# A change to a kernel

A Trainium2 kernel in raw Bass. Each change is traced through the code before it is run; then its result is given, and at the end why.

## The inputs

From the reference program:

~~~python
kernel_name = 'mk_gnn_resnorm_d2_gnn_r32_3a46ba'
~~~

The reference program's inputs, by name, type and shape:

~~~text
x: float32 [50000, 160]
src: int32 [25000]
dst: int32 [25000]
edge_attr_16: float32 [25000, 16]
edge_attr_4: float32 [25000, 4]
edge_attr_64: float32 [25000, 64]
node_vec1: float32 [50000, 1]
L0_gnn_lin1_ws: float32 [64, 64]
L0_gnn_lin1_wv: float32 [32, 32]
L0_gnn_fc_w1: float32 [64, 64]
L0_gnn_fc_w2: float32 [64, 224]
L0_gnn_sc_ws: float32 [64, 96]
L0_gnn_sc_wv: float32 [32, 32]
L0_gnn_lin2_ws: float32 [96, 96]
L0_gnn_lin2_wv: float32 [128, 32]
L1_gnn_Wfc1: float32 [16, 64]
L1_gnn_Wfc2: float32 [64, 192]
L1_gnn_Wsc0: float32 [64, 64]
L1_gnn_Wsc1: float32 [32, 32]
L1_gnn_Wl1_0: float32 [64, 64]
L1_gnn_Wl1_1: float32 [32, 32]
L1_gnn_Wl2_s: float32 [96, 64]
L1_gnn_Wl2_v: float32 [96, 32]
L1_gnn_Wa: float32 [96, 1]
~~~

## The kernel

This version passes the check below. Parts that the changes do not touch are left out, as marked.

~~~python
import math
import numpy as np
import concourse.bass as bass
from concourse import mybir
from contextlib import ExitStack
F32 = mybir.dt.float32
I32 = mybir.dt.int32
ALU = mybir.AluOpType
ACT = mybir.ActivationFunctionType
P = 128
N, E = 50000, 25000
S, V = 64, 32
D = S + 3 * V
M = S + 2 * V
PAIR = 2 * P
NP = -(-E // PAIR)
T = 4
GROUP = T * P
NG = -(-N // GROUP)
N_PAD = NG * GROUP
# ... lines 21 to 32 stand in the diff
PLACE, at_ = {}, 0
for name_, cols_ in PACK:
    PLACE[name_] = slice(at_, at_ + cols_)
    at_ += cols_
PACKED = at_
def wait_count(eng, sem, n):
    if not isinstance(n, int) or n > 0:
        eng.wait_ge(sem, n)
def run_stages(eng, base, count, depth, stages, unroll=4):
    assert (count - depth) % unroll == 0
    for k in range(base, base + depth):
        for lag, f in stages:
            if k - lag >= base:
                f(k - lag, k - lag - base, (k - lag) % unroll)
    with eng.Fori(base + depth, base + count - unroll + 1, unroll) as i:
        for r in range(unroll):
            for lag, f in stages:
                f(i + (r - lag), i + (r - lag - base), (base + depth + r - lag) % unroll)
    for k in range(base + count, base + count + depth):
# ... lines 52 to 57 stand in the diff
    return per * len(range(turn, n, 4))
RING = 8
def program(nc, A, out):
    ctx = ExitStack()
    with ctx:
        def sb(name, shape, dt=F32):
            return ctx.enter_context(nc.sbuf_tensor(name, shape, dt))
        def two(name, shape, dt=F32):
            return [sb(f"{name}{u}", shape, dt) for u in range(2)] * (RING // 2)
        def four(name, shape, dt=F32):
            return [sb(f"{name}{u}", shape, dt) for u in range(4)] * (RING // 4)
        def eight(name, shape, dt=F32):
            return [sb(f"{name}{u}", shape, dt) for u in range(RING)]
        def sem(name):
            return ctx.enter_context(nc.semaphore(name))
        def sem4(name):
            return [sem(f"{name}{u}") for u in range(4)] * (RING // 4)
# ... lines 75 to 80 stand in the diff
        def packed(name, rows=P):
            return weights[0:rows, PLACE[name]]
        fc1 = [packed("fc1_0"), packed("fc1_1", 32)]
        fc2 = [packed(f"fc2_{l}") for l in range(2)]
# ... lines 85 to 91 left out
        zeros = sb("zeros", [P, 16 * 192])
# ... lines 93 to 102 left out
        a_all = sb("a_all", [P, NG, T])
# ... lines 104 to 109 left out
        hidT = two("hidT", [P, P])
# ... lines 111 to 116 left out
        same1 = four("same1", [P, PAIR])
        sums = four("sums", [P, 2, 192])
        prod = two("prod", [P, 2, 3 * V])
        crossA = two("crossA", [P, 2, 3 * V])
        crossB = two("crossB", [P, 2, 3 * V])
        dot = two("dot", [P, 2, V])
# ... lines 123 to 133 stand in the diff
        res = eight("res", [P, T, D])
        stats2 = [sb(f"stats{h}", [P, 2, T, 6]) for h in range(RING // 2)]
        stats = [stats2[u // 2][:, u % 2, :, :] for u in range(RING)]
        mean2, apart, squares, apart2, var_in, var4, neg_mean2, half_rstd = [
            sb(n, [P, 2 * T]) for n in ("mean2", "apart", "squares", "apart2", "var_in", "var4", "neg_mean2", "half_rstd")]
        rstd2 = [sb(f"rstd{h}", [P, 2 * T]) for h in range(RING // 2)]
        shift2 = [sb(f"shift{h}", [P, 2 * T]) for h in range(RING // 2)]
# ... lines 141 to 147 stand in the diff
        ps = ctx.enter_context(nc.psum_tensor("ps", [P, 8 * 512], F32))
        def bank(b, n=512):
            return ps[:, b * 512:b * 512 + n]
# ... lines 151 to 170 stand in the diff
        s_scaled = sem("weights_scaled")
        s_pconst = sem("pool_constants_made")
        s_step = sem("constants_step")
        s_zero = [sem(f"table{l}_zeroed") for l in range(2)]
        s_src = sem("src_loaded")
        s_attr = sem4("attr_loaded")
        s_drow = sem4("dst_row_loaded")
        s_gather = [sem(f"rows_gathered{u}") for u in range(RING)]
        s_scat = sem4("sums_scattered")
        s_sptick = sem("sp_waited")
        s_atick = sem("act_waited")
        s_dtick = sem("dve_waited")
        s_xz = sem("z_gathered_together")
# ... lines 184 to 205 left out
        s_later = sem("later_edges_marked")
        s_stepd = sem("step_to_spare_row")
        s_row = sem("table_rows_ready")
        s_sum = sem("pair_summed")
        s_sumsb = sem("pair_sums_copied")
# ... lines 211 to 220 stand in the diff
        s_res = sem("residual_ready")
        s_bn = sem("stats_ready")
        s_p1, s_p2, s_p3 = [sem(f"variance_step{n}") for n in range(3)]
# ... lines 224 to 226 left out
        s_store = sem4("y_stored")
        s_q1 = sem("count_step1")
        s_q2 = sem("count_step2")
        s_q3 = sem("count_step3")
        s_q4 = sem("count_step4")
        s_q5 = sem("factor_ready")
        i96 = 1 / math.sqrt(96.0)
        scales = [
            (fc1[0][:, :], 1 / 8), (fc1[1][:, :], 1 / 4),
# ... lines 236 to 241 stand in the diff
        for l in range(2):
            SG = LAYERS[l]["SG"]
            v32 = 1 / math.sqrt(32.0)
            scales += [(lin1_m[l][:, 0:S], 1 / 8), (lin1_m[l][:, S:M], v32), (lin1_z[l][:, :], v32),
# ... lines 246 to 248 left out
        def _(sp):
            sp.dma_start(src_all[:, :], A["src_col"]).then_inc(s_src, 16)
            sp.dma_start(weights[:, :], A["weights"]).then_inc(s_w, 16)
            sp.dma_start(dst_all[:, :], A["dst_col"]).then_inc(s_all, 16)
            sp.dma_start(attr_all[:, :, :].rearrange("p a b -> p (a b)"), A["attr6"]).then_inc(s_all, 16)
            sp.dma_start(a_all[:, :, :].rearrange("p g t -> p (g t)"), A["a_node"]).then_inc(s_all, 16)
            for l in range(2):
                base = l * NP
                def load_attr(j, m, u):
                    wait_count(sp, s_hid, j - 3)
                    R2 = 2 * LAYERS[l]["R"]
                    sp.dma_start(attrT[u][0:R2, :], A[f"attrT{l}"][bass.ds(m, 1)].rearrange("a k e -> k (a e)")).then_inc(s_attr[u], 16)
                def load_dst_row(j, m, u):
                    wait_count(sp, s_same, j - 3)
                    sp.dma_start(dst_row[u][:, :], A["dst_row"][bass.ds(m, 1), :].partition_broadcast(P)).then_inc(s_drow[u], 16)
                def clear_table0(j, m, u):
                    if isinstance(m, int) and m == 3:
                        sp.wait_ge(s_fill, 1)
                        W0 = LAYERS[0]["ROW"]
                        for k in range(25):
                            n = min(2048, ROWS - k * 2048)
                            sp.dma_start(table[0][k * 2048:k * 2048 + n, :].rearrange("(p r) c -> p (r c)", p=P),
                                         zeros[:, 0:n // P * W0]).then_inc(s_zero[0], 16)
# ... lines 272 to 293 stand in the diff
                if l == 0:
                    run_stages(sp, 0, NG, 10, [(0, load_turned), (2, load_table)], RING)
                    sp.dma_start(table[1][N_PAD:ROWS, :].rearrange("(p t) c -> p (t c)", p=P),
# ... lines 297 to 304 stand in the diff
        def _(pool):
            nc.gpsimd.memset(ident[:, :], 0.0)
            nc.gpsimd.memset(earlier[:, :], 1.0)
            nc.gpsimd.memset(minus_half[:, :], -0.5)
            nc.gpsimd.iota(spare_i[:, :, :], pattern=[[0, NP], [P, 2]], base=N_PAD, channel_multiplier=1).then_inc(s_step, 1)
            pool.wait_ge(s_step, 1)
            nc.gpsimd.affine_select(out=ident[:, :], in_=ident[:, :], compare_op=ALU.not_equal, fill=1.0,
                                    base=0, pattern=[[-1, P]], channel_multiplier=1)
            nc.gpsimd.affine_select(out=earlier[:, P:PAIR], in_=earlier[:, P:PAIR], compare_op=ALU.is_gt, fill=0.0,
                                    base=0, pattern=[[-1, P]], channel_multiplier=1)
            nc.gpsimd.tensor_copy(spare_row[:, :, :], spare_i[:, :, :]).then_inc(s_pconst, 1)
            for l in range(2):
                rows, width = (A["x_rows"], D + 1) if l == 0 else (x1_rows, D)
                def gather(j):
# ... lines 319 to 321 left out
                    for t in range(2):
                        at = (j - l * NP) * 2 + t
                        pool.indirect_dma_start(
                            out=xg[j % RING][:, t, 0:width], out_offset=None, in_=rows,
                            in_offset=bass.IndirectOffsetOnAxis(ap=src_all[:, at:at + 1], axis=0)).then_inc(s_gather[j % RING], 16)
                def scatter(j):
                    pool.wait_ge(s_sumsb, j + 1)
                    if l == 0:
                        pool.wait_ge(s_row, j + 1)
                    if j > 0:
                        pool.wait_ge(s_scat[(j - 1) % 4], landed(j - 1, (j - 1) % 4, 4, 32))
                    if j == l * NP:
                        pool.wait_ge(s_zero[l], 16 * (25 if l == 0 else NG + 1))
                    W = LAYERS[l]["ROW"]
                    for t in range(2):
                        at = (j - l * NP) * 2 + t
                        pool.indirect_dma_start(
                            out=table[l], out_offset=bass.IndirectOffsetOnAxis(ap=row_all[:, at:at + 1], axis=0),
                            in_=sums[j % 4][:, t, 0:W], in_offset=None, compute_op=ALU.add).then_inc(s_scat[j % 4], 16)
                if l == 0:
                    pool.wait_ge(s_src, 16)
                else:
                    for u in range(4):
                        pool.wait_ge(s_store[u], stored(NG, u))
# ... lines 346 to 350 left out
                def powers(g, m, u):
# ... lines 352 to 355 left out
                    tt, ts = nc.gpsimd.tensor_tensor, nc.gpsimd.tensor_scalar
# ... lines 357 to 360 left out
                    tt(mean2[:, :], st[:, :, 1], st[:, :, 4], ALU.add).then_inc(s_p1, 2)
                    pool.wait_ge(s_p1, g + 1)
                    tt(apart2[:, :], apart[:, :], apart[:, :], ALU.mult)
                    ts(var_in[:, :], squares[:, :], 4.0 / D, 4.0 * EPS, ALU.mult, ALU.add).then_inc(s_p2, 2)
                    ts(neg_mean2[:, :], mean2[:, :], -1.0, None, ALU.mult)
                    pool.wait_ge(s_p2, g + 1)
                    tt(var4[:, :], var_in[:, :], apart2[:, :], ALU.add).then_inc(s_p3, 2)
                    pool.wait_ge(s_p3, g + 1)
                    tt(half_rstd[:, :], var4[:, :], minus_half[:, :], ALU.pow).then_inc(s_rstd, 2)
                    pool.wait_ge(s_rstd, g + 1)
# ... lines 371 to 385 stand in the diff
                    nc.gpsimd.tensor_tensor(gate[u][:, :, :], gate[u][:, :, :], a, ALU.mult).then_inc(s_scgate, 1)
# ... lines 387 to 393 stand in the diff
            pe.wait_ge(s_scaled, 1)
            pe.wait_ge(s_pconst, 1)
            for l in range(2):
                L = LAYERS[l]
                SO, R2 = L["SO"], 2 * L["R"]
                def turn_x(j, m, u):
                    pe.wait_ge(s_gather[u], landed(j, u, RING, 32))
                    pe.wait_ge(s_xz, j + 1)
# ... lines 402 to 404 left out
                    turn(xgT_ps[0:2 * V, 2, :], xz[u][:, :, :], ident[:, :]).then_inc(s_xgT, 1)
                def hidden(j, m, u):
                    pe.wait_ge(s_attr[u], landed(j, u % 4, 4))
                    wait_count(pe, s_hidsb, j)
                    mm(hidT_ps, fc1[l][0:R2, :], attrT[u][0:R2, :], start=True, stop=True).then_inc(s_hid, 1)
                def first_map(j, m, u):
                    pe.wait_ge(s_xgTsb, j + 1)
                    wait_count(pe, s_hs, j)
                    pe.wait_ge(s_hidsb, j + 1)
                    for t in range(2):
                        mm(h_ps[:, t, 0:M], xgT[u][:, t, :], lin1_m[l][:, :], start=True, stop=True)
# ... lines 416 to 424 stand in the diff
                    wait_count(pe, s_midTsb, j)
                    for c in range(2):
                        for t in range(2):
                            last = turn(midT_ps[:, 2 * c + t, :], mid[u][:, t, c * P:(c + 1) * P], ident[:, :])
                    if L["cross"]:
                        for t in range(2):
                            last = turn(midT_ps[0:96, 4 + t, :], mid[u][:, t, 256:352], ident[:, :])
                    last.then_inc(s_midT, 1)
                def second_map(j, m, u):
# ... lines 434 to 436 left out
                    for t in range(2):
                        mm(o_ps[l][:, t, 0:SO + V], midT[u][:, t, :], mapA[l][:, :], start=t == 0, stop=not L["cross"],
                           skip_group_check=True)
                        last = mm(o_ps[l][:, t, SO + V:SO + 4 * V], midT[u][:, 2 + t, :], mapB[l][:, :], start=False,
                                  stop=not L["cross"], skip_group_check=True)
                        if L["cross"]:
                            last = mm(o_ps[l][:, t, SO:SO + 3 * V], midT[u][0:96, 4 + t, :], mapC[:, :], start=False,
                                      stop=True, skip_group_check=True)
                    last.then_inc(s_o, 1)
                def sum_pair(j, m, u):
                    pe.wait_ge(s_ms, j + 1)
                    pe.wait_ge(s_mv, j + 1)
                    pe.wait_ge(s_same, j + 1)
                    wait_count(pe, s_sumsb, j)
# ... lines 451 to 460 stand in the diff
                    for b in range(2):
                        last = mm(o[:, b, :, z:z + V], zT[u][:, :], w_z[:, b * 2 * V:(b + 1) * 2 * V], start=True, stop=True)
# ... lines 463 to 506 stand in the diff
            for l in range(2):
                L = LAYERS[l]
                SO, W = L["SO"], L["ROW"]
                def copy_h(j, m, u):
# ... lines 511 to 515 left out
                    copy(hs[u][:, :, D:D + 2 * V], h_ps[:, :, S:S + 2 * V]).then_inc(s_hs, 1)
                def hidden_act(j, m, u):
                    act.wait_ge(s_hid, j + 1)
                    wait_count(act, s_wd, j - 1)
                    nc.scalar.activation(hidT[u][:, :], hidT_ps, ACT.Silu).then_inc(s_hidsb, 1)
                def copy_z(j, m, u):
                    act.wait_ge(s_gather[u], landed(j, u, RING, 32))
                    wait_count(act, s_xgT, j - 1)
                    copy(xz[u][:, :, :], xg[u][:, :, M:D]).then_inc(s_xz, 1)
                def copy_xT(j, m, u):
# ... lines 526 to 528 left out
                    copy(xgT[u][0:2 * V, 2, :], xgT_ps[0:2 * V, 2, :]).then_inc(s_xgTsb, 1)
                def copy_message(j, m, u):
                    act.wait_ge(s_o, j + 1)
                    wait_count(act, s_sum, j - 1)
                    copy(msg[l][u][:, :, 0:SO], o_ps[l][:, :, 0:SO]).then_inc(s_ms, 1)
                def copy_midT(j, m, u):
                    act.wait_ge(s_midT, j + 1)
                    wait_count(act, s_o, j - 1)
                    last = copy(midT[u][:, 0:4, :], midT_ps[:, 0:4, :])
                    if L["cross"]:
                        last = copy(midT[u][0:96, 4:6, :], midT_ps[0:96, 4:6, :])
                    last.then_inc(s_midTsb, 1)
                def copy_sums(j, m, u):
# ... lines 542 to 565 stand in the diff
                    for t in range(T):
                        last = nc.scalar.activation(y[u][:, t, :], res[u][:, t, :], ACT.Identity,
                                                    scale=rstd[u][:, t:t + 1], bias=shift[u][:, t:t + 1])
                    last.then_inc(s_y, 1)
                def store(g, m, u):
                    act.wait_ge(s_y, g + 1)
                    act.sem_inc(s_atick, 1)
# ... lines 573 to 579 stand in the diff
            nc.vector.memset(zeros[:, :], 0.0).then_inc(s_fill, 1)
            for u in range(2):
                nc.vector.memset(msg[1][u][:, :, 161:162], 1.0)
            dve.wait_ge(s_w, 16)
            for w, f in scales:
                last = nc.vector.tensor_scalar(w, w, f, None, ALU.mult)
            last.then_inc(s_scaled, 1)
# ... lines 587 to 590 left out
            tt(to_spare[:, :], spare_row[:, :, :].rearrange("p j t -> p (j t)"), dst_f[:, :], ALU.subtract).then_inc(s_tsp, 1)
            dve.wait_ge(s_tsp, 1)
            def planes(ap):
                return ap.rearrange("p t (i c) -> p t i c", c=V)
            for l in range(2):
                L = LAYERS[l]
                SO = L["SO"]
                def scale_attr(j, m, u):
                    dve.wait_ge(s_gather[u], landed(j, u, RING, 32))
                    at = bass.ds(m * 2, 2)
                    a = xg[u][:, :, D:D + 1].to_broadcast([P, 2, 6])
                    tt(ea_all[:, at, :], attr_all[:, at, :], a, ALU.mult).then_inc(s_ea, 1)
                def products(j, m, u):
# ... lines 604 to 613 left out
                    tt(planes(prod[u][:, :, :]), hv[:, :, 0:3, :], comp(1), ALU.mult).then_inc(s_prod, 1)
# ... lines 615 to 618 left out
                    last = tt(dot[u][:, :, :], prod[u][:, :, 0:V], prod[u][:, :, V:2 * V], ALU.add)
                    last.then_inc(s_dot1, 1)
# ... lines 621 to 626 left out
                    if L["cross"]:
                        tt(crossA[u][:, :, :], crossA[u][:, :, :], crossB[u][:, :, :], ALU.subtract).then_inc(s_cross, 1)
# ... lines 629 to 632 left out
                    last = tt(o[:, :, S:S + V], dot[u][:, :, :], w[:, :, 160:192], ALU.mult)
                    if L["cross"]:
                        dve.wait_ge(s_cross, j + 1)
                        last = tt(planes(o[:, :, 256:352]), planes(crossA[u][:, :, :]),
                                  w[:, :, 192:224].unsqueeze(2).to_broadcast([P, 2, 3, V]), ALU.mult)
                    last.then_inc(s_mid, 1)
                def message_vectors(j, m, u):
# ... lines 640 to 643 left out
                    tt(planes(pe1[u][:, :, :]), p32, e1, ALU.mult).then_inc(s_pe1, 1)
                def message_sum(j, m, u):
                    dve.wait_ge(s_pe1, j + 1)
                    tt(msg[l][u][:, :, SO:SO + 3 * V], pe1[u][:, :, :], o_ps[l][:, :, SO:SO + 3 * V], ALU.add).then_inc(s_mv, 1)
                def compare(j, m, u):
                    dve.wait_ge(s_drow[u], landed(j, u % 4, 4))
# ... lines 650 to 654 left out
                def mark_later(j, m, u):
                    dve.wait_ge(s_same, j + 1)
                    dve.sem_inc(s_dtick, 1)
# ... lines 658 to 660 left out
                    ttr(out=junk[:, P:], in0=same1[u][:, :], in1=earlier[:, :], scale=1.0, scalar=0.0,
                        op0=ALU.mult, op1=ALU.max, accum_out=is_later[u][:, 1:2]).then_inc(s_later, 1)
                def step_rows(j, m, u):
                    dve.wait_ge(s_later, j + 1)
                    tt(step[u][:, :], is_later[u][:, :], to_spare[:, bass.ds(m * 2, 2)], ALU.mult).then_inc(s_stepd, 1)
                def choose_rows(j, m, u):
# ... lines 667 to 710 stand in the diff
                    wait_count(dve, s_shift, g - 6 - u % 2)
                    for t in range(T):
# ... lines 713 to 721 stand in the diff
        at = PLACE[name].start + col
        w[row:row + block.shape[0], at:at + block.shape[1]] = block
    for l, (w1, w2, l1s, l1v, scs, scv) in enumerate([
            ("L0_gnn_fc_w1", "L0_gnn_fc_w2", "L0_gnn_lin1_ws", "L0_gnn_lin1_wv", "L0_gnn_sc_ws", "L0_gnn_sc_wv"),
            ("L1_gnn_Wfc1", "L1_gnn_Wfc2", "L1_gnn_Wl1_0", "L1_gnn_Wl1_1", "L1_gnn_Wsc0", "L1_gnn_Wsc1")]):
# ... lines 727 to 733 stand in the diff
            put(f"lin1_m{l}", S + c * V, S + c * V, g[l1v])
            put(f"self_m{l}", S + c * V, SG + c * V, g[scv])
            put(f"lin1_z{l}", c * V, c * V, g[l1v])
        for t in range(T):
            put(f"self_z{l}", t * V, t * V, g[scv])
# ... lines 739 to 748 left out
def kernel(**inputs):
# ... lines 750 to 756 left out
    turned = padded.reshape(NG, P, T, D).transpose(0, 3, 2, 1).reshape(NG, D, GROUP)
    a_node = np.zeros(N_PAD, a.dtype)
    a_node[:N] = a[:, 0]
    def edges(v, fill=0):
        p = np.full((NP * PAIR,) + v.shape[1:], fill, v.dtype)
        p[:E] = v
        return p.reshape((NP, 2, P) + v.shape[1:])
    src, dst = edges(g["src"]), edges(g["dst"], N)
# ... lines 765 to 771 stand in the diff
        "dst_col": dst.transpose(2, 0, 1).reshape(P, NP * 2),
        "dst_row": dst.reshape(NP, PAIR),
        "attr6": attr.transpose(2, 0, 1, 3).reshape(P, NP * 12),
        "attrT0": edges(g["edge_attr_64"]).transpose(0, 1, 3, 2).reshape(NP, 128, P),
        "attrT1": edges(g["edge_attr_16"]).transpose(0, 1, 3, 2).reshape(NP, 32, P),
# ... lines 777 to 786 left out
~~~

## The check

Each version is built for the chip and then run in the instruction-level simulator with its race detector on. The run must end, and the outputs must be finite and agree with the reference within bounds. A version can fail by a data race, a semaphore race, a deadlock, NaN or inf, wrong values, a read of memory that it has not written, or a refusal by the build. The simulator fills memory that was never written with NaN and refuses most reads of bytes that still belong to an earlier tile. The race detector takes semaphore waits and drains, with what follows from them, as order. Queue order serves between TensorE's matmuls and transposes, except in the row-tile case below; on another engine it does not order a compute instruction's write after an earlier compute instruction's read, whatever the distance. It also counts as data races, when nothing orders them, two engines on one PSUM bank and 32-partition quadrant, reads included; two matmuls from different row tiles of one tiling mode into one bank and quadrant; and two Pool instructions in which different Q7 cores both read or both write the same 16 partitions, the cores being counted from each operand's start partition. A wait on an engine's compute instruction covers its earlier compute instructions. Most reads of SBUF or PSUM bytes last written under another tensor's name are refused, padding included.

## Change 1, to the kernel above

~~~diff
--- before.py
+++ after.py
@@ -21,12 +21,12 @@
 ROWS = N_PAD + PAIR
 H = 64
 EPS = 1e-5
-WARM = [6, 6]
+WARM = 6
 LAYERS = [
     dict(R=64, W=224, SO=96, SG=96, ROW=192, cross=True),
     dict(R=16, W=192, SO=65, SG=64, ROW=162, cross=False),
 ]
-PACK = [("fc1_0", 2 * H), ("fc1_1", 2 * H), ("fc2_0", 224), ("fc2_1", 192),
+PACK = [("fc1_0", 2 * H), ("fc1_1", 2 * H), ("fc2_0", 224), ("fc2_1", 384),
         ("lin1_m0", M), ("lin1_m1", M), ("lin1_z0", 2 * V), ("lin1_z1", 2 * V),
         ("mapA0", 128), ("mapA1", 97), ("mapB0", 96), ("mapB1", 96), ("mapC", 96),
         ("self_m0", 160), ("self_m1", 128), ("self_z0", 128), ("self_z1", 128)]
@@ -52,6 +52,8 @@
         for lag, f in stages:
             if k - lag < base + count:
                 f(k - lag, k - lag - base, (k - lag) % unroll)
+def first_of(u):
+    return NG + (u - NG) % 4
 def landed(j, turn, ring, per=16):
     return (j - turn) * (per // ring) + per
 def stored(n, turn, per=16):
@@ -75,6 +77,7 @@
         def dram(name, shape):
             return nc.dram_tensor(name, shape, F32, kind="Internal").ap()
         x1_rows = dram("x1_rows", (N_PAD, D))
+        base_rows = dram("base_rows", (N_PAD, D))
         table = [dram(f"table{l}", (ROWS, LAYERS[l]["ROW"])) for l in range(2)]
         ident = sb("ident", [P, P])
         weights = sb("weights", [P, PACKED])
@@ -123,11 +126,11 @@
         is_later = two("is_later", [P, 2])
         step = two("step", [P, 2])
         junk = sb("junk", [P, 3 * P])
-        xzT = four("xzT", [P, GROUP + P])
-        xT = [w[0:M, 0:GROUP] for w in xzT]
-        zT = [w[0:T * V, GROUP:GROUP + P] for w in xzT]
-        x1g = four("x1g", [P, T, D])
+        xT = four("xT", [M, GROUP])
+        zT = four("zT", [T * V, P])
+        x1g = eight("x1g", [P, T, D])
         x1z = two("x1z", [P, T, V])
+        z1T = four("z1T", [2 * V, 2, P])
         tab2 = [sb(f"tab{h}", [P, 2, T * 192]) for h in range(RING // 2)]
         tab = [tab2[u // 2][:, u % 2, :].rearrange("p (t c) -> p t c", t=T) for u in range(RING)]
         gate = two("gate", [P, T, 96])
@@ -141,7 +144,7 @@
         rstd = [rstd2[u // 2][:, u % 2 * T:(u % 2 + 1) * T] for u in range(RING)]
         shift = [shift2[u // 2][:, u % 2 * T:(u % 2 + 1) * T] for u in range(RING)]
         y = four("y", [P, T, D])
-        small = two("small", [P, T, 4])
+        small2 = [sb(f"small{h}", [P, 4, 2, T]) for h in range(RING // 2)]
         W1 = LAYERS[1]["ROW"]
         tab1_2 = [w[:, :, 0:T * W1].rearrange("p g (t c) -> p g t c", c=W1) for w in tab2]
         tab1 = [tab1_2[u // 2][:, u % 2, :, :] for u in range(RING)]
@@ -151,20 +154,19 @@
         xgT_ps = bank(0, 384).rearrange("p (k e) -> p k e", k=3)
         hidT_ps = bank(1)[:, 384:512]
         h_ps = bank(1, 2 * D).rearrange("p (t c) -> p t c", t=2)
-        w_ps = [ps[:, 1024:2048].rearrange("p (t c) -> p t c", t=2)[:, :, 0:L["W"]] for L in LAYERS]
+        w_ps = [ps[:, 1024:2048].rearrange("p (t c) -> p t c", t=2)[:, :, 0:LAYERS[0]["W"]],
+                bank(2, 2 * LAYERS[1]["W"]).rearrange("p (t c) -> p t c", t=2)]
         midT_ps = bank(4, 768).rearrange("p (k e) -> p k e", k=6)
         o_ps = [bank(6, 2 * (L["SO"] + 128)).rearrange("p (t c) -> p t c", t=2) for L in LAYERS]
         sum_ps = [bank(7, 2 * L["ROW"]).rearrange("p (t c) -> p t c", t=2) for L in LAYERS]
-        def rows_of(b, n):
-            return ps[:, b * 512:(b + 2) * 512].rearrange("p (t c) -> p t c", t=T)[:, :, 0:n]
-        n0_ps = [rows_of(2 * u, 192) for u in range(2)]
-        x0_ps = [rows_of(4 + 2 * u, D) for u in range(2)]
-        x1T_ps = [bank(2 * u) for u in range(2)]
-        z1T_ps = [bank(2 * u + 1, P) for u in range(2)]
-        n1_ps = [ps[:, (2 + u) * 1024:(3 + u) * 1024].rearrange("p (b c) -> p b c", b=2)[:, :, 0:2 * D]
+        n0_ps = [ps[:, u * 1024:(u + 1) * 1024].rearrange("p (b c) -> p b c", b=2)[:, :, 0:384]
                  .rearrange("p b (t c) -> p b t c", t=2) for u in range(2)]
-        n0_ps, x0_ps, x1T_ps, z1T_ps, n1_ps = [
-            b * (RING // 2) for b in (n0_ps, x0_ps, x1T_ps, z1T_ps, n1_ps)]
+        x0_ps = [bank(4 + 2 * u).rearrange("p (t c) -> p t c", t=T) for u in range(2)]
+        z0_ps = [bank(5 + 2 * u, T * V).rearrange("p (t c) -> p t c", t=T) for u in range(2)]
+        x1T_ps = bank(5, 2 * P)
+        z1T_ps = bank(5)[0:2 * V, 2 * P:3 * P]
+        n1_ps = bank(3, 2 * D).rearrange("p (t c) -> p t c", t=2)
+        n0_ps, x0_ps, z0_ps = [b * (RING // 2) for b in (n0_ps, x0_ps, z0_ps)]
         s_w = sem("weights_loaded")
         s_all = sem("edge_arrays_loaded")
         s_fill = sem("weights_cleared")
@@ -211,10 +213,15 @@
         s_nxT = sem4("turned_x_loaded")
         s_nx = sem4("node_inputs_loaded")
         s_z1 = sem("self_connection_added")
+        s_x1z = sem("z_of_x1_together")
+        s_n1 = sem("self_connection_done_layer1")
+        s_bstore = sem4("base_stored")
+        s_base = sem4("base_loaded")
         s_nT = sem("nodes_turned")
         s_nTsb = sem("nodes_turned_copied")
         s_np = sem("self_connection_done")
         s_xb = sem("x_turned_back")
+        s_added = sem("table_row_added")
         s_scgate = sem("gates_scaled")
         s_gate = sem("gates_ready")
         s_f = sem("gated_ready")
@@ -236,6 +243,7 @@
             (fc2[0][:, 0:160], 1 / 8), (fc2[0][:, 160:192], 1 / 8 / math.sqrt(3.0)),
             (fc2[0][:, 192:224], 1 / 8 / math.sqrt(2.0)),
             (fc2[1][:, 0:160], 1 / 8), (fc2[1][:, 160:192], 1 / 8 / math.sqrt(3.0)),
+            (fc2[1][:, 192:352], 1 / 8), (fc2[1][:, 352:384], 1 / 8 / math.sqrt(3.0)),
             (mapA[0][:, 0:96], i96 / 4), (mapA[0][:, 96:128], 1 / math.sqrt(128.0) / 4),
             (mapB[0][:, :], 1 / math.sqrt(128.0) / 4), (mapC[:, :], 1 / math.sqrt(128.0) / 4),
             (mapA[1][:, :], i96), (mapB[1][:, :], i96)]
@@ -272,22 +280,38 @@
                 def clear_table1(j, m, u):
                     sp.dma_start(table[1][bass.ds(m * GROUP, GROUP), :].rearrange("(p t) c -> p (t c)", t=T),
                                  zeros[:, 0:T * LAYERS[1]["ROW"]]).then_inc(s_zero[1], 16)
+                def load_x1(g, m, u):
+                    v = u % 4
+                    wait_count(sp, s_bstore[v], landed(g - 4, first_of(v), 4))
+                    sp.sem_inc(s_sptick, 1)
+                    sp.dma_start(x1g[v][:, :, :].rearrange("p t c -> p (t c)"),
+                                 x1_rows[bass.ds(m * GROUP, GROUP), :].rearrange("(p t) c -> p (t c)", t=T)).then_inc(s_nxT[v], 32)
+                def store_base(g, m, u):
+                    v = u % 4
+                    sp.wait_ge(s_z1, 2 * (g + 1 - NG))
+                    sp.dma_start(base_rows[bass.ds(m * GROUP, GROUP), :].rearrange("(p t) c -> p (t c)", t=T),
+                                 x1g[v][:, :, :].rearrange("p t c -> p (t c)")).then_inc(s_bstore[v], 16)
                 assert NP == NG
-                run_stages(sp, base, NP, 10, [(0, load_attr), (0, load_dst_row)] + [(0, clear_table0), (4, clear_table1)] * (l == 0), RING)
+                if l == 1:
+                    for u in range(4):
+                        sp.wait_ge(s_store[u], stored(NG, u))
+                run_stages(sp, base, NP, 10, [(0, load_attr), (0, load_dst_row)] +
+                           ([(0, clear_table0), (4, clear_table1)] if l == 0 else [(4, store_base), (0, load_x1)]), RING)
                 W = LAYERS[l]["ROW"]
                 def load_turned(g, m, u):
                     wait_count(sp, s_xb, g - 3)
-                    sp.dma_start(xzT[u][:, :], A["xzT"][bass.ds(m, 1)].rearrange("a k n -> k (a n)")).then_inc(s_nxT[u], 32)
-                def load_x1(g, m, u):
-                    wait_count(sp, s_z1, g - 3 - NG)
+                    sp.dma_start(xT[u][:, :], A["xT"][bass.ds(m, 1)].rearrange("a k n -> k (a n)")).then_inc(s_nxT[u], 16)
+                    sp.dma_start(zT[u][:, :], A["zT"][bass.ds(m, 1)].rearrange("a k n -> k (a n)")).then_inc(s_nxT[u], 16)
+                def load_base(g, m, u):
+                    wait_count(sp, s_res, g - 7)
                     sp.sem_inc(s_sptick, 1)
                     sp.dma_start(x1g[u][:, :, :].rearrange("p t c -> p (t c)"),
-                                 x1_rows[bass.ds(m * GROUP, GROUP), :].rearrange("(p t) c -> p (t c)", t=T)).then_inc(s_nxT[u], 32)
+                                 base_rows[bass.ds(m * GROUP, GROUP), :].rearrange("(p t) c -> p (t c)", t=T)).then_inc(s_base[u], 16)
                 def load_table(g, m, u):
                     if isinstance(m, int) and m == 0:
                         for v in range(4):
                             sp.wait_ge(s_scat[v], stored((l + 1) * NP, v, 32))
-                    wait_count(sp, s_res if l else s_np, g - 7)
+                    wait_count(sp, s_res, g - 7)
                     sp.sem_inc(s_sptick, 1)
                     sp.dma_start(tab2[u // 2][:, u % 2, 0:T * W],
                                  table[l][bass.ds(m * GROUP, GROUP), :].rearrange("(p t) c -> p (t c)", t=T)).then_inc(s_nx[u], 16)
@@ -297,8 +321,8 @@
                                  zeros[:, 0:2 * LAYERS[1]["ROW"]]).then_inc(s_zero[1], 16)
                 else:
                     for u in range(4):
-                        sp.wait_ge(s_store[u], stored(NG, u))
-                    run_stages(sp, NG, NG, 10, [(0, load_x1), (2, load_table)], RING)
+                        sp.wait_ge(s_bstore[u], landed(2 * NG - 4 + (u - 2 * NG) % 4, first_of(u), 4))
+                    run_stages(sp, NG, NG, 10, [(0, load_base), (2, load_table)], RING)
             for u in range(4):
                 sp.wait_ge(s_store[u], stored(2 * NG, u))
         @block.gpsimd
@@ -371,15 +395,17 @@
                     tt(shift2[h][:, :], neg_mean2[:, :], half_rstd[:, :], ALU.mult)
                     ts(rstd2[h][:, :], half_rstd[:, :], 2.0, None, ALU.mult).then_inc(s_shift, 2)
                 def factor(g, m, u):
+                    if u % 2 == 0:
+                        return
                     tt = nc.gpsimd.tensor_tensor
-                    tb, q = tab1[u], small[u]
+                    h = u // 2
+                    q = small2[h]
                     pool.wait_ge(s_q2, g + 1 - NG)
-                    a_of = a_all[:, bass.ds(m, 1), :].rearrange("p g t -> p (g t)")
-                    tt(q[:, :, 1], a_of, q[:, :, 1], ALU.mult).then_inc(s_q3, 1)
+                    tt(q[:, 1, :, :], a_all[:, bass.ds(m - 1, 2), :], q[:, 1, :, :], ALU.mult).then_inc(s_q3, 2)
                     pool.wait_ge(s_q3, g + 1 - NG)
-                    tt(q[:, :, 2], q[:, :, 1], tb[:, :, 0], ALU.mult).then_inc(s_q4, 1)
+                    tt(q[:, 2, :, :], q[:, 1, :, :], tab1_2[h][:, :, :, 0], ALU.mult).then_inc(s_q4, 2)
                     pool.wait_ge(s_q4, g + 1 - NG)
-                    tt(q[:, :, 3], q[:, :, 2], q[:, :, 1], ALU.mult).then_inc(s_q5, 1)
+                    tt(q[:, 3, :, :], q[:, 2, :, :], q[:, 1, :, :], ALU.mult).then_inc(s_q5, 2)
                 def scale_gates(g, m, u):
                     pool.wait_ge(s_gate, g + 1)
                     a = a_all[:, bass.ds(m, 1), :].rearrange("p g t -> p (g t)").unsqueeze(2).to_broadcast([P, T, 96])
@@ -387,7 +413,7 @@
                 if l == 0:
                     run_stages(pool, 0, NG, 10, [(0, scale_gates), (3, powers)], RING)
                 else:
-                    run_stages(pool, NG, NG, 10, [(0, factor), (1, powers)], RING)
+                    run_stages(pool, NG, NG, 10, [(0, factor), (5, powers)], RING)
         @block.tensor
         def _(pe):
             mm, turn = nc.tensor.matmul, nc.tensor.transpose
@@ -416,9 +442,12 @@
                     mm(h_ps[:, :, M:D], xgT[u][0:2 * V, 2, :], lin1_z[l][:, :], start=True, stop=True).then_inc(s_h, 1)
                 def edge_weights(j, m, u):
                     wait_count(pe, s_mid, j)
-                    for t in range(2):
-                        q = slice(t * H, (t + 1) * H)
-                        last = mm(w_ps[l][:, t, :], hidT[u][q, :], fc2[l][q, :], start=True, stop=True)
+                    if l == 0:
+                        for t in range(2):
+                            q = slice(t * H, (t + 1) * H)
+                            last = mm(w_ps[0][:, t, :], hidT[u][q, :], fc2[0][q, :], start=True, stop=True)
+                    else:
+                        last = mm(w_ps[1].rearrange("p t c -> p (t c)"), hidT[u][:, :], fc2[1][:, :], start=True, stop=True)
                     last.then_inc(s_wd, 1)
                 def turn_mid(j, m, u):
                     pe.wait_ge(s_mid, j + 1)
@@ -451,10 +480,39 @@
                     mm(sum_ps[l][:, 0, :], same0[u][:, :], msg[l][u][:, 0, :], start=True, stop=False)
                     mm(sum_ps[l][:, 0, :], same1[u][:, 0:P], msg[l][u][:, 1, :], start=False, stop=True)
                     mm(sum_ps[l][:, 1, :], same1[u][:, P:PAIR], msg[l][u][:, 1, :], start=True, stop=True).then_inc(s_sum, 1)
+                def turn1(g, b, u):
+                    v = u % 4
+                    pe.wait_ge(s_nxT[v], landed(g, v, 4, 32))
+                    pe.wait_ge(s_x1z, g + 1 - NG)
+                    wait_count(pe, s_nTsb, 2 * (g - NG) + b)
+                    for t in range(2):
+                        turn(x1T_ps[:, t * P:(t + 1) * P], x1g[v][:, 2 * b + t, 0:M], ident[:, :])
+                    turn(z1T_ps, x1z[v][:, 2 * b:2 * b + 2, :], ident[:, :]).then_inc(s_nT, 1)
+                def nodes1(g, b, u):
+                    v = u % 4
+                    pe.wait_ge(s_nTsb, 2 * (g - NG) + b + 1)
+                    wait_count(pe, s_z1, 2 * (g - NG) + b)
+                    for t in range(2):
+                        q = slice((2 * b + t) * P, (2 * b + t + 1) * P)
+                        mm(n1_ps[:, t, 0:M], xT[v][:, q], self_m[1][:, :], start=True, stop=True)
+                    mm(n1_ps[:, :, M:D], z1T[v][:, b, :], self_z[1][0:2 * V, 0:2 * V], start=True, stop=True).then_inc(s_n1, 1)
+                def turn1a(g, m, u):
+                    turn1(g, 0, u)
+                def turn1b(g, m, u):
+                    turn1(g, 1, u)
+                def nodes1a(g, m, u):
+                    nodes1(g, 0, u)
+                def nodes1b(g, m, u):
+                    nodes1(g, 1, u)
                 if l == 1:
                     pe.wait_ge(s_res, NG)
-                run_stages(pe, l * NP, NP, 10, [(1, first_map), (0, hidden), (1, edge_weights), (0, turn_x),
-                                                (3, second_map), (2, turn_mid), (5, sum_pair)], RING)
+                if l == 0:
+                    run_stages(pe, 0, NP, 10, [(1, first_map), (0, hidden), (1, edge_weights), (0, turn_x),
+                                               (3, second_map), (2, turn_mid), (5, sum_pair)], RING)
+                else:
+                    run_stages(pe, NP, NP, 10, [(1, first_map), (0, hidden), (1, edge_weights), (2, nodes1a), (0, turn_x),
+                                                (1, turn1a), (3, second_map), (2, turn_mid), (1, turn1b),
+                                                (2, nodes1b), (5, sum_pair)], RING)
                 def self_connection(o, z, u, w_m, w_z):
                     for t in range(T):
                         mm(o[:, t // 2, t % 2, 0:z], xT[u][:, t * P:(t + 1) * P], w_m[:, :], start=True, stop=True)
@@ -463,44 +521,18 @@
                     last.then_inc(s_np, 1)
                 def nodes0(g, m, u):
                     pe.wait_ge(s_nxT[u], landed(g, u % 4, 4, 32))
-                    wait_count(pe, s_f, g - 1)
-                    o = n0_ps[u]
-                    for t in range(T):
-                        mm(o[:, t, 0:160], xT[u][:, t * P:(t + 1) * P], self_m[0][:, :], start=t % 2 == 0, stop=False,
-                           skip_group_check=True)
-                    for b in range(2):
-                        mm(o[:, 2 * b:2 * b + 2, 160:192], zT[u][:, :], self_z[0][:, b * 2 * V:(b + 1) * 2 * V],
-                           start=False, stop=False, skip_group_check=True)
-                    pe.wait_ge(s_nx[u], landed(g, u % 4, 4))
-                    for t in range(T):
-                        last = mm(o[:, t, :], ident[:, :], tab[u][:, t, :], start=False, stop=True, skip_group_check=True)
-                    last.then_inc(s_np, 1)
+                    wait_count(pe, s_added, g - 1)
+                    self_connection(n0_ps[u], 160, u, self_m[0], self_z[0])
                 def turn_back(g, m, u):
                     wait_count(pe, s_res, g - 1)
                     for t in range(T):
-                        turn(x0_ps[u][:, t, 0:M], xT[u][:, t * P:(t + 1) * P], ident[:, :])
-                    for b in range(2):
-                        q = slice(b * 2 * V, (b + 1) * 2 * V)
-                        last = turn(x0_ps[u][:, 2 * b:2 * b + 2, M:D], zT[u][q, :], ident[q, q])
-                    last.then_inc(s_xb, 1)
-                def turn1(g, m, u):
-                    pe.wait_ge(s_nxT[u], landed(g, u % 4, 4, 32))
-                    pe.wait_ge(s_xz, g + 1 + 2 * NP - NG)
-                    wait_count(pe, s_nTsb, g - 1 - NG)
-                    for t in range(T):
-                        turn(x1T_ps[u][:, t * P:(t + 1) * P], x1g[u][:, t, 0:M], ident[:, :])
-                    turn(z1T_ps[u], x1z[u][:, :, :], ident[:, :]).then_inc(s_nT, 1)
-                def nodes1(g, m, u):
-                    pe.wait_ge(s_nTsb, g + 1 - NG)
-                    wait_count(pe, s_z1, g - 1 - NG)
-                    self_connection(n1_ps[u], M, u, self_m[1], self_z[1])
-                pe.wait_ge(s_sumsb, (l + 1) * NP)
-                for _ in range(WARM[l]):
-                    mm(ps[:, 0:512], ident[:, :], zeros[:, 0:512], start=True, stop=True)
+                        turn(x0_ps[u][:, t, :], xT[u][:, t * P:(t + 1) * P], ident[:, :])
+                    turn(z0_ps[u].rearrange("p t c -> p (t c)"), zT[u][:, :], ident[:, :]).then_inc(s_xb, 1)
                 if l == 0:
-                    run_stages(pe, 0, NG, 10, [(1, turn_back), (0, nodes0)], RING)
-                else:
-                    run_stages(pe, NG, NG, 10, [(0, turn1), (1, nodes1)], RING)
+                    pe.wait_ge(s_sumsb, NP)
+                    for _ in range(WARM):
+                        mm(ps[:, 0:512], ident[:, :], zeros[:, 0:512], start=True, stop=True)
+                    run_stages(pe, 0, NG, 10, [(0, nodes0), (1, turn_back)], RING)
         @block.scalar
         def _(act):
             copy = nc.scalar.copy
@@ -542,24 +574,35 @@
                     act.wait_ge(s_sum, j + 1)
                     wait_count(act, s_scat[u % 4], landed(j - 4, u % 4, 4, 32))
                     copy(sums[u][:, :, 0:W], sum_ps[l][:, :, :]).then_inc(s_sumsb, 1)
-                run_stages(act, l * NP, NP, 10, [(0, copy_z), (1, copy_h), (0, hidden_act), (0, copy_xT),
-                                                 (3, copy_message), (2, copy_midT), (5, copy_sums)], RING)
+                def copy_z1(g, m, u):
+                    v = u % 4
+                    act.wait_ge(s_nxT[v], landed(g, v, 4, 32))
+                    wait_count(act, s_nT, 2 * (g - 1 - NG))
+                    copy(x1z[v][:, :, :], x1g[v][:, :, M:D]).then_inc(s_x1z, 1)
+                def copy_nT(g, b, u):
+                    v = u % 4
+                    act.wait_ge(s_nT, 2 * (g - NG) + b + 1)
+                    wait_count(act, s_n1, 2 * (g - NG - 3) + b)
+                    copy(xT[v][:, 2 * b * P:2 * (b + 1) * P], x1T_ps)
+                    copy(z1T[v][:, b, :], z1T_ps).then_inc(s_nTsb, 1)
+                def copy_nTa(g, m, u):
+                    copy_nT(g, 0, u)
+                def copy_nTb(g, m, u):
+                    copy_nT(g, 1, u)
+                if l == 0:
+                    run_stages(act, 0, NP, 10, [(0, copy_z), (1, copy_h), (0, hidden_act), (0, copy_xT),
+                                                (3, copy_message), (2, copy_midT), (5, copy_sums)], RING)
+                else:
+                    run_stages(act, NP, NP, 10, [(0, copy_z), (1, copy_h), (0, hidden_act), (0, copy_xT),
+                                                 (1, copy_nTa), (3, copy_message), (2, copy_midT), (0, copy_z1),
+                                                 (1, copy_nTb), (5, copy_sums)], RING)
                 def gates(g, m, u):
-                    act.wait_ge(s_np, g + 1)
+                    act.wait_ge(s_added, g + 1)
                     wait_count(act, s_f, g - 1)
                     for t in range(T):
                         a = a_all[:, bass.ds(m, 1), t:t + 1].rearrange("p g t -> p (g t)")
-                        last = nc.scalar.activation(gate[u][:, t, :], n0_ps[u][:, t, 0:96], ACT.Sigmoid, scale=a)
+                        last = nc.scalar.activation(gate[u][:, t, :], tab[u][:, t, 0:96], ACT.Sigmoid, scale=a)
                     last.then_inc(s_gate, 1)
-                def copy_z1(g, m, u):
-                    act.wait_ge(s_nxT[u], landed(g, u % 4, 4, 32))
-                    wait_count(act, s_nT, g - 1 - NG)
-                    copy(x1z[u][:, :, :], x1g[u][:, :, M:D]).then_inc(s_xz, 1)
-                def copy_nT(g, m, u):
-                    act.wait_ge(s_nT, g + 1 - NG)
-                    wait_count(act, s_np, g - 1)
-                    copy(xT[u][:, :], x1T_ps[u])
-                    copy(zT[u][:, :], z1T_ps[u]).then_inc(s_nTsb, 1)
                 def normalise(g, m, u):
                     act.wait_ge(s_shift, g + 1)
                     wait_count(act, s_store[u], landed(g - 4, u % 4, 4))
@@ -573,7 +616,7 @@
                     to = x1_rows if l == 0 else out
                     act.dma_start(to[bass.ds(m * GROUP, GROUP), :].rearrange("(p t) c -> p (t c)", t=T),
                                   y[u][:, :, :].rearrange("p t c -> p (t c)")).then_inc(s_store[u], 16)
-                run_stages(act, l * NG, NG, 10, ([(0, gates)] if l == 0 else [(0, copy_z1), (1, copy_nT)]) + [(7, store), (6, normalise)], RING)
+                run_stages(act, l * NG, NG, 10, ([(0, gates), (7, store), (6, normalise)] if l == 0 else [(9, store), (8, normalise)]), RING)
         @block.vector
         def _(dve):
             tt, stt = nc.vector.tensor_tensor, nc.vector.scalar_tensor_tensor
@@ -667,44 +710,57 @@
                     dve.wait_ge(s_stepd, j + 1)
                     at = bass.ds(m * 2, 2)
                     tt(row_all[:, at], step[u][:, :], dst_f[:, at], ALU.add).then_inc(s_row, 1)
+                def add_self(g, m, b, u):
+                    v = u % 4
+                    dve.wait_ge(s_n1, 2 * (g - NG) + b + 1)
+                    for t in range(2):
+                        a = a_all[:, bass.ds(m, 1), 2 * b + t:2 * b + t + 1].rearrange("p g t -> p (g t)")
+                        last = stt(x1g[v][:, 2 * b + t, :], n1_ps[:, t, :], a, x1g[v][:, 2 * b + t, :], ALU.mult, ALU.add)
+                    last.then_inc(s_z1, 1)
+                def add_self_a(g, m, u):
+                    add_self(g, m, 0, u)
+                def add_self_b(g, m, u):
+                    add_self(g, m, 1, u)
                 if l == 0:
                     run_stages(dve, 0, NP, 10, [
                         (4, message_vectors), (0, scale_attr), (2, compare), (4, message_sum), (2, mark_later),
                         (1, products), (2, step_rows), (3, choose_rows)], RING)
                 else:
                     run_stages(dve, NP, NP, 10, [
-                        (4, message_vectors), (2, compare), (4, message_sum), (1, products)], RING)
+                        (4, message_vectors), (2, compare), (4, message_sum), (2, add_self_a), (1, products), (2, add_self_b)], RING)
+                def add_table(g, m, u):
+                    dve.wait_ge(s_np, g + 1)
+                    dve.wait_ge(s_nx[u], landed(g, u % 4, 4))
+                    t4 = tab[u][:, :, :].rearrange("p (b t) c -> p b t c", b=2)
+                    tt(t4, n0_ps[u], t4, ALU.add).then_inc(s_added, 1)
                 def gated0(g, m, u):
                     dve.wait_ge(s_scgate, g + 1)
                     wait_count(dve, s_y, g - 7)
-                    tt(res[u][:, :, 0:S], n0_ps[u][:, :, 0:S], gate[u][:, :, 0:S], ALU.mult)
-                    tt(planes(res[u][:, :, S:D]), planes(n0_ps[u][:, :, 96:192]),
+                    tt(res[u][:, :, 0:S], tab[u][:, :, 0:S], gate[u][:, :, 0:S], ALU.mult)
+                    tt(planes(res[u][:, :, S:D]), planes(tab[u][:, :, 96:192]),
                        gate[u][:, :, S:96].unsqueeze(2).to_broadcast([P, T, 3, V]), ALU.mult).then_inc(s_f, 1)
                 def residual0(g, m, u):
                     dve.wait_ge(s_f, g + 1)
                     dve.wait_ge(s_xb, g + 1)
-                    tt(res[u][:, :, :], res[u][:, :, :], x0_ps[u], ALU.add).then_inc(s_res, 1)
-                def residual1(g, m, u):
-                    tb, q = tab1[u], small[u]
-                    dve.wait_ge(s_nx[u], landed(g, u % 4, 4))
-                    wait_count(dve, s_res, g - 1)
-                    nc.vector.tensor_scalar(q[:, :, 0], tb[:, :, 161], 1.0, None, ALU.max).then_inc(s_q1, 1)
-                    dve.wait_ge(s_np, g + 1)
+                    tt(res[u][:, :, 0:M], res[u][:, :, 0:M], x0_ps[u], ALU.add)
+                    tt(res[u][:, :, M:D], res[u][:, :, M:D], z0_ps[u], ALU.add).then_inc(s_res, 1)
+                def mean_factor(g, m, u):
+                    if u % 2 == 0:
+                        return
+                    h = u // 2
+                    q = small2[h]
+                    for v in (u - 1, u):
+                        dve.wait_ge(s_nx[v], landed(g + v - u, v % 4, 4))
+                    nc.vector.tensor_scalar(q[:, 0, :, :], tab1_2[h][:, :, :, 161], 1.0, None, ALU.max).then_inc(s_q1, 2)
+                    dve.wait_ge(s_q1, g + 1 - NG)
+                    nc.vector.reciprocal(q[:, 1, :, :], q[:, 0, :, :]).then_inc(s_q2, 2)
+                def table_row1(g, m, u):
+                    dve.wait_ge(s_base[u], landed(g, first_of(u), 4))
+                    dve.wait_ge(s_q5, g + 1 - NG)
                     wait_count(dve, s_y, g - 7)
-                    def self_connection(t):
-                        a = a_all[:, bass.ds(m, 1), t:t + 1].rearrange("p g t -> p (g t)")
-                        return stt(res[u][:, t, :], n1_ps[u][:, t // 2, t % 2, :], a, x1g[u][:, t, :], ALU.mult, ALU.add)
-                    self_connection(0)
-                    dve.wait_ge(s_q1, g + 1 - NG)
-                    nc.vector.reciprocal(q[:, :, 1], q[:, :, 0]).then_inc(s_q2, 1)
-                    for t in range(1, T):
-                        last = self_connection(t)
-                    last.then_inc(s_z1, 1)
-                def table_row1(g, m, u):
-                    dve.wait_ge(s_z1, g + 1 - NG)
-                    dve.wait_ge(s_q5, g + 1 - NG)
                     for t in range(T):
-                        last = stt(res[u][:, t, :], tab1[u][:, t, 1:161], small[u][:, t, 3:4], res[u][:, t, :], ALU.mult, ALU.add)
+                        last = stt(res[u][:, t, :], tab1[u][:, t, 1:161], small2[u // 2][:, 3, u % 2, t:t + 1], x1g[u][:, t, :],
+                                   ALU.mult, ALU.add)
                     last.then_inc(s_res, 1)
                 def stats_of(g, m, u):
                     dve.wait_ge(s_res, g + 1)
@@ -713,9 +769,9 @@
                         last = nc.vector.bn_stats(stats[u][:, t, :], res[u][:, t, :])
                     last.then_inc(s_bn, 1)
                 if l == 0:
-                    run_stages(dve, 0, NG, 10, [(1, gated0), (2, stats_of), (1, residual0)], RING)
+                    run_stages(dve, 0, NG, 10, [(2, gated0), (0, add_table), (2, residual0), (3, stats_of)], RING)
                 else:
-                    run_stages(dve, NG, NG, 10, [(0, residual1), (1, stats_of), (0, table_row1)], RING)
+                    run_stages(dve, NG, NG, 10, [(0, mean_factor), (4, stats_of), (3, table_row1)], RING)
 def weights_of(g):
     w = np.zeros((P, PACKED), np.float32)
     def put(name, row, col, block):
@@ -727,7 +783,7 @@
         R, SG, SO = LAYERS[l]["R"], LAYERS[l]["SG"], LAYERS[l]["SO"]
         for t in range(2):
             put(f"fc1_{l}", t * R, t * H, g[w1])
-            put(f"fc2_{l}", t * H, 0, g[w2])
+            put(f"fc2_{l}", t * H, t * 192 * l, g[w2])
         put(f"lin1_m{l}", 0, 0, g[l1s])
         put(f"self_m{l}", 0, 0, g[scs])
         for c in range(2):
@@ -765,7 +821,7 @@
     attr = edges(g["edge_attr_4"])[..., [0, 1, 2, 3, 1, 2]]
     arrays = {
         "x_rows": np.concatenate([planar, a], 1),
-        "xzT": np.concatenate([turned[:, :M], turned[:, M:].reshape(NG, V, T, P).transpose(0, 2, 1, 3).reshape(NG, T * V, P)], 2),
+        "xT": turned[:, :M], "zT": turned[:, M:].reshape(NG, V, T, P).transpose(0, 2, 1, 3).reshape(NG, T * V, P),
         "a_node": a_node.reshape(NG, P, T).transpose(1, 0, 2).reshape(P, NG * T),
         "src_col": src.transpose(2, 0, 1).reshape(P, NP * 2),
         "weights": weights_of(g),
~~~

### Trace

1. The hunks in order, with N = 50000, so NG = NP = 98, and RING = 8.
- WARM becomes a scalar; `fc2_1` widens from 192 to 384 columns.
- `first_of(u)` is new. DRAM `base_rows` is new.
- `xzT` splits into `xT` and `zT`. `x1g` grows to eight buffers; `z1T` and `small2` are new.
- PSUM: `w_ps[1]` bank 2; `n0_ps` banks 0-3; `x0_ps` 4/6; `z0_ps` 5/7; `x1T_ps` and `z1T_ps` bank 5; `n1_ps` bank 3.
- New semaphores: `s_x1z`, `s_n1`, `s_bstore`(4), `s_base`(4), `s_added`.
- SP: `load_x1` and `store_base` join the layer-1 edge loop; `load_base` joins the layer-1 node loop.
- Pool: `factor` works per pair; layer-1 `powers` moves to lag 5.
- PE: `turn1` and `nodes1` in halves inside the edge loop; layer-0 nodes simplified.
- ACT: `copy_z1`, `copy_nT` in the edge loop; `gates` reads `tab`.
- DVE: `add_self`, `add_table`, `mean_factor`, new `table_row1`.
- Host: block-placed `fc2_1`, separate `xT` and `zT`.

2. Weights. Is the merged layer-1 product right? `put(f"fc2_{l}", t * H, t * 192 * l, ...)` gives a block diagonal for l=1: rows 0-63 to columns 0-191, rows 64-127 to columns 192-383. `mm(w_ps[1]..., hidT[u][:, :], fc2[1][:, :])` has K=128 and 384 fp32 outputs in one bank. The second block is scaled by the added `192:352` and `352:384` lines. Values hold.

3. Layer-0 node PSUM. `nodes0(g)` waits `s_added >= g-1`, so `add_table(g-2)` has read the same banks. `turn_back(g)` waits `s_res >= g-1`, so `residual0(g-2)` has read x0 and z0. `gates` now reads SBUF. No engine pair meets in a bank.

4. Can layer 0 deadlock? In DVE iteration i, `residual0(i-2)` needs `turn_back(i-2)`, in PE iteration i-1. That needs `nodes0(i-1)`, so `s_added >= i-2`, and `residual0(i-4)`; both come from earlier DVE iterations. `add_table(i)` needs `load_table(i)`, behind `load_turned(i+2)`, which needs `s_xb >= i-1`, again `turn_back(i-2)`. No cycle.

5. `s_nx` in layer 0 has four semaphores for eight buffers. Can loads g-4 and g be in flight together? Before `load_table(g)`, SP passed `load_turned(g+2)` with `s_xb >= g-1`. `turn_back(g-2)` waited `s_res >= g-3`, so `residual0(g-4)` ended, after `add_table(g-4)`, which waited for `s_nx` of g-4. Closed.

6. Layer-1 edge loop, SP. `first_of` gives 100, 101, 98, 99 for v = 0..3. At g=98, `landed(94, 98, 4)` = -16+16 = 0, so no wait; at g=102 it is 16, the first base store. A middle trip g=110, v=2: (106-98)*4+16 = 48, three stores (98, 102, 106). `store_base(k-4)` stands before `load_x1(k)`. The final wait is 384 for v=0,1 and 400 for v=2,3, matching 24 and 25 stores. `s_nxT` at g=98: (98-2)*8+32 = 800 = 24*32 from layer 0 plus 32. All agree. `load_x1(g)` follows the landed store of g-4, hence the consumers of its load, so `s_nxT` has one load in flight.

7. Layer-1 edge loop, PE, ACT, DVE. Bank 5 carries only x1T and z1T, since layer 1 leaves midT blocks 4 and 5 unused. `turn1` waits for the previous `s_nTsb`. Bank 3 is rewritten only after `wait_count(pe, s_z1, 2*(g-NG)+b)`. Is there a cycle? `nodes1b(k-2)` needs `add_self_a(k-2)`, in DVE iteration k behind `message_sum(k-4)`, whose `second_map(k-4)` is in PE iteration k-1. `turn1b(k-1)` needs `copy_nTa(k-1)`, behind `copy_xT(k)`, whose `turn_x(k)` precedes it on PE. `copy_z1(k)` needs `turn1b(k-2)`. No cycle. K=64 in the z product meets `self_z[1][0:2*V, 0:2*V]`, two diagonal blocks, as wanted.

8. Pair factors. `mean_factor` runs at odd g: g=99 waits for tables 98 and 99, increments by 2, and all q-waits are g+1-NG = 2. Reuse of `small2[h]` eight groups later follows `table_row1(g-8)`, which waited `s_q5`. Closed.

9. `s_nx` in layer 1. `load_table(g)` stands after `load_base(g+2)`, which waited `s_res >= g-5`, so `table_row1(g-6)` ended in DVE iteration g-3. For even g, `mean_factor(g-3)` came before and waited for tables g-4 and g-3; for odd g, `mean_factor(g-4)` waited for g-5 and g-4. Table g-4 has landed. Closed.

10. `s_base` is `sem4`, while `x1g` is now eight buffers. Can load_base(g-4) and load_base(g) be in flight together? The load is `wait_count(sp, s_res, g - 7)` and then `.then_inc(s_base[u], 16)`. The only reader is `dve.wait_ge(s_base[u], landed(g, first_of(u), 4))` in `table_row1`. The wait before load g proves `table_row1(g-8)`, thus base g-8. `mean_factor` waits on `s_nx`, a different DMA. `load_table(g-3)`, the nearest earlier SP step, waits `s_res >= g-10`.

11. First trips with numbers. PE waited `s_res >= 98` before layer 1, so `s_res` is already 98 at the node loop. `load_base(98)` through `load_base(105)` wait for 91 to 98 and all pass at once. `load_base(98)` (u=2) and `load_base(102)` (u=6) both increment the physical semaphore `s_base2`, with no wait covering base 98 between them. `table_row1(98)` waits for 16. The interleaved `load_table(98)` waits only for scatters and `s_res >= 91`.

12. Does SP queue order rescue it? The Trainium skill's DMA page says a DMA spreads over up to 16 engines that finish independently, that completion is not FIFO per issuing engine, and that two DMAs sharing a semaphore can satisfy a threshold before the first has landed. So, by this semaphore alone, the 16 can be made of increments from base 98 and base 102. The suspicion stands.

13. Remaining places. `load_base` overwrites `x1g[0..3]` only after all base stores are waited for. Reading `base_rows` follows the same waits. `table_row1` reuse of `res` waits `s_y >= g-7`. The full SBUF total cannot be formed, as declarations are left out. `store_base` has a wait without the tick that `load_x1` has, but no printed line gives the tick a correctness role.

14. Weighing. Arithmetic, banks and stage order trace clean. The one fault is `s_base`: four semaphores over eight in-flight loads. What is likely broken is the wait itself, so a semaphore race is forecast.

Verdict before the run: it fails with a semaphore race (chance of passing: 12 in 100).

### Result

The version failed with a semaphore race.

~~~text
SemaphoreRace: DVE (I-11833) waits for semaphore $166 node_inputs_loaded2 >= 400, which can be met by SP (I-950) (incremented it to 400) and also by SP (I-974) (incremented it to 416): on hardware the wait may pass after either.
~~~

## Trying a fix

DVE's wait for 400 on `node_inputs_loaded2` is `mean_factor(99)` waiting for table 98: (98-2)*4+16. SP's increment to 400 is load 98, and the one to 416 is load 102. `load_table(102)` requires `s_res` 95 and the preceding `load_base(104)` requires 97; layer 0 already left 98. Step 9 missed this: `s_res >= g-5` proves no layer-1 group before g=104. The tail also misses it: loads 194 and 195 follow only `s_res >= 188`. The change replaced `load_x1`, whose `s_z1` wait held these loads back, by `load_base`. A repair must separate increments four groups apart. Eight semaphores match the eight buffers and the existing `s_res >= g-7` wait; tighter waits would shorten the lookahead. `s_base` too has four semaphores for eight buffers.

~~~diff
--- before.py
+++ after.py
@@ -212,10 +212,10 @@
         s_sumsb = sem("pair_sums_copied")
         s_nxT = sem4("turned_x_loaded")
-        s_nx = sem4("node_inputs_loaded")
+        s_nx = [sem(f"node_inputs_loaded{u}") for u in range(RING)]
         s_z1 = sem("self_connection_added")
         s_x1z = sem("z_of_x1_together")
         s_n1 = sem("self_connection_done_layer1")
         s_bstore = sem4("base_stored")
-        s_base = sem4("base_loaded")
+        s_base = [sem(f"base_loaded{u}") for u in range(RING)]
         s_nT = sem("nodes_turned")
         s_nTsb = sem("nodes_turned_copied")
@@ -731,5 +731,5 @@
                 def add_table(g, m, u):
                     dve.wait_ge(s_np, g + 1)
-                    dve.wait_ge(s_nx[u], landed(g, u % 4, 4))
+                    dve.wait_ge(s_nx[u], landed(g, u, RING))
                     t4 = tab[u][:, :, :].rearrange("p (b t) c -> p b t c", b=2)
                     tt(t4, n0_ps[u], t4, ALU.add).then_inc(s_added, 1)
@@ -751,10 +751,10 @@
                     q = small2[h]
                     for v in (u - 1, u):
-                        dve.wait_ge(s_nx[v], landed(g + v - u, v % 4, 4))
+                        dve.wait_ge(s_nx[v], landed(g + v - u, v, RING))
                     nc.vector.tensor_scalar(q[:, 0, :, :], tab1_2[h][:, :, :, 161], 1.0, None, ALU.max).then_inc(s_q1, 2)
                     dve.wait_ge(s_q1, g + 1 - NG)
                     nc.vector.reciprocal(q[:, 1, :, :], q[:, 0, :, :]).then_inc(s_q2, 2)
                 def table_row1(g, m, u):
-                    dve.wait_ge(s_base[u], landed(g, first_of(u), 4))
+                    dve.wait_ge(s_base[u], landed(g, NG + (u - NG) % RING, RING))
                     dve.wait_ge(s_q5, g + 1 - NG)
                     wait_count(dve, s_y, g - 7)
~~~

Loads on one semaphore are now eight groups apart, and `s_res >= g-7` proves that group g-8 was consumed, across the layer boundary and in the tails too. Counts: table 98 waits for (98-2)*2+16 = 208, thirteen loads; base 98 waits for 16, base 106 for 32. Eight more semaphores are needed; the room for them rests partly on left-out lines, but looks ample. A fault hidden behind this one is the main remaining risk. Chance of passing: 85 in 100.

The patched version passed the check.

The run confirms that the patched version passes; it was not run on a chip. It cures the fault: loads four groups apart no longer share a semaphore, and no wait was added, so the lookahead stays. It costs eight more semaphores. No run reported `s_base` or tested its hunks alone. The printed code shows no further place with this slip.

## Why change 1 failed

The rule behind the message: a wait must not be reachable by an increment that it does not count, unless that increment is ordered after the wait or after the increments counted. The Trainium skill's DMA page gives the ground: two DMAs in flight on one semaphore can fill a count before the first has landed.

Before the change, `load_x1(104)` waited for `s_z1 >= 3`, a layer-local count, hence for `residual1(100)`, which follows the wait for table 98. In the tail, `load_x1(195)` waited for `s_z1 >= 94`, hence for `residual1(191)`. With the change, a chip could read a table buffer that has not fully landed (not run).

The trace in hindsight. The semaphore race was forecast from `s_base` (steps 10 to 12), which is not the one reported.
- Step 9, "Table g-4 has landed. Closed", is false at g=102: `s_res >= 97` is met by layer 0's 98, and layer 1 starts at group 98, so the wait proves nothing about table 98. Load 103, with `s_res >= 98`, fails alike for table 99. At g=194 no `load_base(196)` exists; `s_res >= 188` proves only tables up to 189, not 190, and 195 has the same gap for 191.
- Step 14, "The one fault is `s_base`", is false: the fault reported is in `s_nx`.
- Step 5, "SP passed load_turned(g+2)", and step 4, "behind load_turned(i+2)", are false for 96 and 97, where no such load exists. `load_turned(97)` with `s_xb >= 94` still proves `add_table(93)`, which precedes `residual0(91)` on DVE, so layer 0 holds.

To carry over. When a change replaces a layer-local wait by one on a counter that runs across layers, recompute the first and last trips of the later layer for every DMA semaphore set that has fewer slots than there are buffers in flight.
